# A change to a kernel

A Trainium2 kernel in raw Bass. Each change is traced through the code before it is run; then its result is given, and at the end why.

## The inputs

From the reference program:

~~~python
kernel_name = 'mk_seq_postln_d1_jaxref_r4_981e43'
~~~

The reference program's inputs, by name, type and shape:

~~~text
L0_attn_x: float32 [32, 512, 256]
L0_attn_W_attn: float32 [256, 512]
L0_attn_b_attn: float32 [512]
L0_attn_W_k2: float32 [256, 256]
L0_attn_b_k2: float32 [256]
L0_attn_W_proj: float32 [256, 256]
L0_attn_b_proj: float32 [256]
L0_ffn_router_indices: int32 [512, 2]
L0_ffn_routing_weights: float32 [512, 8]
L0_ffn_gate_up_proj: float32 [8, 256, 512]
L0_ffn_gate_up_proj_bias: float32 [8, 512]
L0_ffn_down_proj: float32 [8, 256, 256]
L0_ffn_down_proj_bias: float32 [8, 256]
~~~

## The kernel

This version passes the check below. Parts that the changes do not touch are left out, as marked.

~~~python
from contextlib import ExitStack
import numpy as np
# ... lines 3 to 8 stand in the diff
ACT = mybir.ActivationFunctionType
P = 128
HEADS, HEAD_DIM = 16, 16
GROUP = 4
GROUPS = HEADS // GROUP
# ... lines 14 to 34 stand in the diff
          (4, 9): ("k2", 0, 4), (5, 9): ("k2", 1, 5)}
N_PIECES = len(PIECES)
RING, KEY_DEPTH, MAX_DEPTH, JUNK = 6, 2, 3, 2
FFN_SLOTS = (3, 4, 5, 7, 8, 9)
def piece_ending(place, slot, ahead, batches):
    if (place, slot) not in PIECES:
        return None
# ... lines 42 to 53 stand in the diff
    assert (tokens, width) == (512, 256) and routed == tokens and inter == width and batches > 1
    end = UNITS * batches
    n_rows = experts * inter2 // P
    last = blocks - 1
    ctx = ExitStack()
    with ctx:
        def sb(name, shape, dt=F32):
            return ctx.enter_context(nc.sbuf_tensor(name, shape, dt))
        def ps(name, cols):
            return ctx.enter_context(nc.psum_tensor(name, [P, cols], F32))
        def sem(name):
            return ctx.enter_context(nc.semaphore(name))
        ident = sb("ident", [P, P])
        wq = sb("wq", [P, halves, 2 * halves, P])
        wk2 = sb("wk2", [P, halves, halves, P])
# ... lines 69 to 97 stand in the diff
        den = sb("den", [P, blocks, GROUP])
        rden = sb("rden", [P, blocks, GROUP])
        stats = sb("stats", [P, blocks, 6])
# ... lines 101 to 103 left out
        rstd = sb("rstd", [P, 5, blocks])
        shift = sb("shift", [P, blocks])
        x1_routed = sb("x1_routed", [P, blocks, width])
        score_t = [ps(f"score_t{i}", 512) for i in range(KEY_DEPTH)]
        score = [ps(f"score{i}", 512) for i in range(MAX_DEPTH)]
        out_t = ps("out_t", 512)
# ... lines 110 to 169 stand in the diff
        EXPERTS_FROM, PER_EXPERT = 10, 6
        n_steps = EXPERTS_FROM + PER_EXPERT * (experts + 1)
        step_times = [SLOTS * u + s for u in range(ffn_first, end) for s in FFN_SLOTS]
# ... lines 173 to 190 left out
        def unit_parts(unit):
            return unit // UNITS, unit % UNITS // GROUPS, unit % GROUPS
# ... lines 193 to 219 left out
        def take_stats(e, m, t, src):
            if t == 0 and m:
                e.wait_ge(s_aggr, m)
            e.bn_stats(stats[:, t, :], src[:, t, :]).then_inc(s_stats, 1)
        def aggregate(e, m):
            e.wait_ge(s_stats, blocks * (m + 1))
            if m:
                e.wait_ge(s_ln, 7 * m)
            for t in range(blocks):
                done = e.bn_aggr(mean_var[:, t, :], stats[:, t, :])
            done.then_inc(s_aggr, 1)
# ... lines 231 to 252 stand in the diff
                b = ahead + 1
                if (place, slot) == (5, 2) and 0 <= b < batches:
                    if b == 0:
                        e.wait_ge(s_const, 2)
                    else:
# ... lines 258 to 266 stand in the diff
                        e.wait_ge(s_apply, blocks)
# ... lines 268 to 294 stand in the diff
                    e.dma_start(out[b].rearrange("(t p) c -> p t c", p=P), resid[:, :, :]).then_inc(s_out, 16)
                if step_at.get(time) == LOADS:
                    e.wait_ge(s_key, SLOTS * last_batch)
                    e.dma_start(chosen_i, router_indices.rearrange("(t p) k -> p t k", p=P)).then_inc(s_fin, 16)
                    e.dma_start(route, routing_weights.rearrange("(t p) k -> p t k", p=P)).then_inc(s_fin, 16)
                    e.dma_start(down_b[0:experts, :], b_down).then_inc(s_fin, 16)
                    e.dma_start(up_b_rows[0:n_rows, :], b_up.rearrange("x (r p) -> (x r) p", p=P)).then_inc(s_fin, 16)
# ... lines 302 to 321 left out
        def _(e):
# ... lines 323 to 337 left out
            for time in times:
                unit, slot = divmod(time, SLOTS)
                place, ahead = unit % UNITS, unit // UNITS
                if 0 <= unit < end and slot % 2:
# ... lines 342 to 344 left out
                    e.wait_ge(s_exp, time + 1)
                    e.affine_select(out=view, in_=view, compare_op=ALU.is_ge, fill=0.0, base=-unit_parts(unit)[1],
                                    pattern=[[0, runs], [0, cut], [1, P]], channel_multiplier=-1).then_inc(s_mask, 1)
                if (place, slot) == (1, 5) and 0 <= ahead - 1 < batches:
                    wide = bass.AP(bias2[:, :].tensor, bias2[:, :].offset, [list(bias2[:, :].ap[0]), [0, blocks], [1, width]])
                    if ahead == 1:
# ... lines 351 to 366 stand in the diff
                    chans = slice(g * GROUP * HEAD_DIM, (g + 1) * GROUP * HEAD_DIM)
                    y = y_sum[b % 2][:, :, chans].rearrange("p t (h d) -> p t h d", d=HEAD_DIM)
                    e.wait_ge(s_normal, done + 1)
                    if a:
                        if g == 0:
                            e.wait_ge(s_value2, GROUPS * (b + 1))
                        e.tensor_tensor(y, y, y_second[g % 2][:, :, :, :], ALU.add).then_inc(s_added, 1)
# ... lines 374 to 399 left out
        def _(e):
            e.preload_act_table_set("natural_log_exp_and_others")
            for time in times:
                unit, slot = divmod(time, SLOTS)
                place, ahead = unit % UNITS, unit // UNITS
                if 0 <= unit < end:
                    pair = time // 2
# ... lines 407 to 414 stand in the diff
                for a, b in ((0, ahead + 1), (1, ahead)):
                    if (place, slot) == ((7, 0), (3, 0))[a] and 0 <= b < batches:
# ... lines 417 to 423 stand in the diff
                    kind, hf, b, n = piece
# ... lines 425 to 461 stand in the diff
                        guess_rstd(e, first_norm(b) + second)
                for second, at in ((0, ((4, 8), (5, 0), (5, 2), (5, 4))), (1, ((6, 8), (7, 0), (7, 2), (7, 4)))):
                    if (place, slot) in at and second <= b < batches:
# ... lines 465 to 490 left out
                if made and made[2] == 1:
                    n = halves * made[0] + made[1]
                    e.wait_ge(s_fsig, n + 1)
                    e.activation(sigm[n % 2], sigm[n % 2], ACT.Ln).then_inc(s_finv, 1)
                    e.wait_ge(s_finv, 2 * n + 1)
                    e.activation(sigm[n % 2], sigm[n % 2], ACT.Exp, scale=-1.0).then_inc(s_finv, 1)
            guess_rstd(e, NORMS - 1)
            for t in range(blocks):
                apply_norm(e, NORMS - 1, t, result, ffn)
# ... lines 500 to 507 stand in the diff
                for h in range(GROUP):
                    n, col = BANK_OF[h, kb]
                    pair = (SLOTS * unit + n) // 2
                    at = n % 2 * 512 + col + first - P * kb
                    if h == 0 or BANK_OF[h, kb][0] // 2 != BANK_OF[h - 1, kb][0] // 2:
                        e.wait_ge(s_mask, pair + 1)
                    done = e.matmul(out_t[32 * h:32 * h + 32, first:first + count], value[:, kb, GROUP * g + h, :],
                                    prob[pair % RING][:, at:at + count], start=start, stop=stop, skip_group_check=True)
                done.then_inc(s_pv, 1)
# ... lines 517 to 553 stand in the diff
                        e.wait_ge(s_value2, GROUPS * b + g + 1)
                    elif g == 0:
                        e.wait_ge(s_value1, b + 1)
                    if unit:
                        e.wait_ge(s_heads, unit)
# ... lines 559 to 564 left out
                    if slot == 2:
                        weigh(unit - 1, 2, 2 * P, 2 * P, stop=True)
                if slot == 5 and 0 <= unit - 1 < end:
                    e.wait_ge(s_heads, unit)
# ... lines 569 to 577 stand in the diff
                for c in range(halves):
                    piece = piece_ending(place, slot + 1 - c, ahead, batches)
# ... lines 580 to 589 stand in the diff
                                e.wait_ge(s_attended, 2 * ahead)
# ... lines 591 to 619 stand in the diff
                    for hf in range(halves):
# ... lines 621 to 627 stand in the diff
                                done = e.transpose(misc[:, t * P:(t + 1) * P], y_sum[b % 2][:, t, hf * P:(hf + 1) * P], ident[:, :])
                            done.then_inc(s_yt_pe, 1)
                    for pair in range(2):
                        for j in range(2):
                            if (place, slot) == (2 + pair, 3 + j):
# ... lines 633 to 639 stand in the diff
                                    done = e.matmul(misc[:, j * width:(j + 1) * width], y_t[:, c, t * P:(t + 1) * P], wp[:, c, :],
                                                    start=(c == 0), stop=(c == halves - 1))
                                if j:
                                    done.then_inc(s_proj, 1)
# ... lines 644 to 689 left out
                if made:
# ... lines 691 to 696 left out
                    if (ex, pair) != (0, 0):
                        e.wait_ge(s_facc, 2 * (2 * ex + pair))
                    for j in range(2):
                        t = 2 * pair + j
                        for c in range(halves):
                            done = e.matmul(banks[DOWN][:, j * width:(j + 1) * width], inner[ex % 2][:, c, t * P:(t + 1) * P],
                                            down_w[ex % 2][:, c, :], start=(c == 0), stop=(c == halves - 1))
# ... lines 704 to 728 stand in the diff
                if 0 <= unit + LEAD < end:
                    b, a, g = unit_parts(unit + LEAD)
                    number = time + SLOTS * LEAD
                    for i, (h, qb, col) in enumerate(MAX_BANKS[slot]):
                        head, n = GROUP * g + h, P * (qb + 1)
                        mask = mask_first[:, :] if a and qb == 0 else mask_rows[a][:, tokens - n:tokens]
                        count = MAX_BEFORE[SLOTS] * (unit + LEAD) + MAX_BEFORE[slot] + i
                        if i == 0:
                            e.wait_ge(s_qry, number + 1)
# ... lines 738 to 769 stand in the diff
                    sums = heads[:, :, :, HEAD_DIM]
                    chans = slice(g * GROUP * HEAD_DIM, (g + 1) * GROUP * HEAD_DIM)
                    y = y_sum[b % 2][:, :, chans].rearrange("p t (h d) -> p t h d", d=HEAD_DIM)
                    wide = bass.AP(rden[:, :, :].tensor, rden[:, :, :].offset,
                                   [list(rden[:, :, :].ap[0]), [GROUP, blocks], [1, GROUP], [0, HEAD_DIM]])
                    e.wait_ge(s_turned, unit)
                    if a:
                        e.tensor_scalar(den[:, :, :], sums, 1e-30, None, ALU.max).then_inc(s_den, 1)
# ... lines 778 to 860 left out
                if made and made[2] == 1:
# ... lines 862 to 865 left out
                        e.wait_ge(s_fdn, 2 * (ex - 1))
                    e.tensor_tensor(inner[ex % 2][:, fb, :], lift[n % 2], sigm[n % 2], ALU.mult).then_inc(s_finner, 1)
            e.wait_ge(s_facc, 4 * experts)
# ... lines 869 to 884 stand in the diff
    args.append(nc.dram_tensor("layer_out", shape, F32, kind="ExternalOutput").ap())
    build_layer(nc, *args)
    result = run_bass_kernel_spmd(nc, [arrays], core_ids=[0])
    return result.results[0]["layer_out"]
~~~

## The check

Each version is built for the chip and then run in the instruction-level simulator with its race detector on. The run must end, and the outputs must be finite and agree with the reference within bounds. A version can fail by a data race, a semaphore race, a deadlock, NaN or inf, wrong values, a read of memory that it has not written, or a refusal by the build. The simulator fills memory that was never written with NaN and refuses most reads of bytes that still belong to an earlier tile.

## Change 1, to the kernel above

~~~diff
--- before.py
+++ after.py
@@ -3,6 +3,7 @@
 import concourse.bass as bass
 from concourse import mybir
 F32 = mybir.dt.float32
+F32R = mybir.dt.float32r
 BF16 = mybir.dt.bfloat16
 I32 = mybir.dt.int32
 ALU = mybir.AluOpType
@@ -14,21 +15,22 @@
 UNITS = 2 * GROUPS
 SLOTS = 10
 LEAD = 5
-PARTS_Q = (0, 0, 1, 0, 2, 1)
-PARTS_K = (0, 1, 0, 2, 0, 1)
+HIGH, LOW = 0, 1
+PARTS_Q = (HIGH, HIGH, LOW)
+PARTS_K = (HIGH, LOW, HIGH)
 TERMS = len(PARTS_Q)
 SCORE_ROWS = TERMS * HEAD_DIM
-MAX_PARTS = 3
+MAX_PARTS = 2
+SIDES, SIDE = 2, 64
 MASKED = -1e30
 LN_EPS = 1e-5
 HUGE = 3e38
-TWO_ONES = np.array([0x3F803F80], np.uint32).view(np.float32).item()
 SWIGLU_ALPHA, LIMIT = 1.702, 7.0
 KEY_BANKS = [[(h, 0, 0)] for h in range(4)] + [[(h, 3, 0), (h, 1, 128)] for h in range(4)] + [
-    [(0, 2, 0), (1, 2, 256)], [(2, 2, 0), (3, 2, 256)]]
+    [(0, 2, 0), (2, 2, 256)], [(1, 2, 0), (3, 2, 256)]]
 BANK_OF = {(h, kb): (n, col) for n, parts in enumerate(KEY_BANKS) for h, kb, col in parts}
-MAX_BANKS = [[(h, 3, 0)] for h in range(4)] + [[(h, 2, 0), (h, 0, 384)] for h in range(4)] + [
-    [(0, 1, 0), (1, 1, 256)], [(2, 1, 0), (3, 1, 256)]]
+MAX_BANKS = [[(h, 3, 0)] for h in (1, 0, 3, 2)] + [[(h, 2, 0), (h, 0, 384)] for h in (1, 0, 3, 2)] + [
+    [(1, 1, 0), (3, 1, 256)], [(0, 1, 0), (2, 1, 256)]]
 MAX_BEFORE = [sum(len(b) for b in MAX_BANKS[:n]) for n in range(SLOTS + 1)]
 TRIANGLES = [(512, 2, 1), (512, 2, 1), (512, 2, 2), (512, 2, 2), (256, 4, 1)]
 PIECES = {(7, 9): ("k", 0, 0), (0, 9): ("q", 0, 1), (1, 9): ("k", 1, 2), (2, 9): ("q", 1, 3),
@@ -42,12 +44,13 @@
     kind, hf, turn = PIECES[place, slot]
     b = ahead + (2 if place == UNITS - 1 else 1)
     return (kind, hf, b, N_PIECES * b + turn) if 0 <= b < batches else None
-def build_layer(nc, x, w_attn, b_attn, w_k2, b_k2, w_proj, b_proj,
+def build_layer(nc, x, x_turned, w_attn, b_qk, w_k2, w_proj, b_proj,
                 router_indices, routing_weights, w_up, b_up, w_down, b_down, out):
     batches, tokens, width = x.shape
     blocks = tokens // P
     halves = width // P
-    heads_half = HEADS // halves
+    pairs = HEADS // SIDES
+    pairs_half = pairs // halves
     experts, _, inter2 = w_up.shape
     inter = inter2 // 2
     routed = router_indices.shape[0]
@@ -69,29 +72,29 @@
         wp = sb("wp", [P, halves, width])
         bias_qk = sb("bias_qk", [P, 3 * halves])
         bias2 = sb("bias2", [P, width])
-        stack_q = [sb(f"stack_q{i}", [P, HEADS, tokens], BF16) for i in range(2)]
-        stack_k = [sb(f"stack_k{i}", [P, HEADS, tokens], BF16) for i in range(2)]
-        stack_k2 = [sb(f"stack_k2{i}", [P, HEADS, tokens], BF16) for i in range(2)]
+        stacks_at = nc.sbuf_base
+        stack_q = [sb(f"stack_q{i}", [P, pairs, tokens], F32R) for i in range(2)]
+        stack_k = [sb(f"stack_k{i}", [P, pairs, tokens], F32R) for i in range(2)]
+        stack_k2 = [sb(f"stack_k2{i}", [P, pairs, tokens], F32R) for i in range(2)]
+        prob_at = nc.sbuf_base
         prob = [sb(f"prob{i}", [P, 1024]) for i in range(RING)]
+        ones = nc.alloc_sbuf_tensor_at("ones", [2 * MAX_PARTS, pairs, tokens], F32R, offset=prob_at)
         value1 = sb("value1", [P, blocks, HEADS, 32])
         value2 = sb("value2", [P, blocks, HEADS, 32])
-        x_in = [sb(f"x_in{i}", [P, blocks, width]) for i in range(2)]
+        x_in = sb("x_in", [P, blocks, width])
         x_next = sb("x_next", [P, blocks, width])
         resid = sb("resid", [P, blocks, width])
         y_sum = [sb(f"y_sum{i}", [P, blocks, width]) for i in range(2)]
         y_second = [sb(f"y_second{i}", [P, blocks, GROUP, HEAD_DIM]) for i in range(2)]
         y_t = sb("y_t", [P, halves, tokens])
-        x_t = sb("x_t", [P, halves, tokens])
+        x_t = [sb(f"x_t{i}", [P, halves, tokens]) for i in range(2)]
         heads_t = sb("heads_t", [P, tokens])
-        part_h = [sb(f"part_h{i}", [P, tokens], BF16) for i in range(2)]
-        part_m = [sb(f"part_m{i}", [P, tokens], BF16) for i in range(2)]
-        part_l = [sb(f"part_l{i}", [P, tokens], BF16) for i in range(2)]
-        part_r = [sb(f"part_r{i}", [P, tokens]) for i in range(2)]
-        max_cols = [sb(f"max_cols{i}", [P, 2, HEADS, blocks]) for i in range(2)]
-        neg_h = sb("neg_h", [64, P], BF16)
-        neg_m = sb("neg_m", [64, P], BF16)
-        neg_l = sb("neg_l", [64, P], BF16)
-        neg_r = sb("neg_r", [64, P])
+        part_f = [sb(f"part_f{i}", [P, tokens]) for i in range(2)]
+        part_h = [sb(f"part_h{i}", [P, tokens], F32R) for i in range(2)]
+        part_l = [sb(f"part_l{i}", [P, tokens], F32R) for i in range(2)]
+        max_cols = [sb(f"max_cols{i}", [P, 2, SIDES, pairs, blocks]) for i in range(2)]
+        neg_h = sb("neg_h", [64, P], F32R)
+        neg_l = sb("neg_l", [64, P], F32R)
         mask_rows = [sb(f"mask_rows{i}", [P, tokens], BF16) for i in range(2)]
         mask_first = sb("mask_first", [P, P], BF16)
         junk = [sb(f"junk{i}", [P, tokens], BF16) for i in range(JUNK)]
@@ -110,60 +113,54 @@
         misc = ps("misc", 512)
         turn = ps("turn", 512)
         s_weights, s_rows, s_next, s_resid, s_out = (sem(f"s_{n}") for n in ("weights", "rows", "next", "resid", "out"))
-        s_x = [sem(f"s_x{i}") for i in range(2)]
+        s_x, s_xt = sem("s_x"), [sem(f"s_xt{i}") for i in range(2)]
         s_stack = {(kind, hf): sem(f"s_stack_{kind}{hf}") for kind in ("q", "k", "k2") for hf in range(halves)}
         s_maxrow = [sem(f"s_maxrow{i}") for i in range(2)]
-        s_const, s_ones, s_sorted, s_bias_t, s_bias = (sem(f"s_{n}") for n in ("const", "ones", "sorted", "bias_t", "bias"))
-        s_key, s_qry, s_pv, s_turned, s_xt_pe, s_piece, s_yt_pe, s_proj, s_neg_pe = (
-            sem(f"s_{n}") for n in ("key", "qry", "pv", "turned", "xt_pe", "piece", "yt_pe", "proj", "neg_pe"))
-        s_exp, s_heads, s_xt, s_high, s_mid, s_yt, s_negh, s_negm, s_rstd, s_apply = (
-            sem(f"s_{n}") for n in ("exp", "heads", "xt", "high", "mid", "yt", "negh", "negm", "rstd", "apply"))
-        s_max, s_rest, s_negr, s_value1, s_den, s_rden, s_normal, s_attended, s_stats, s_aggr = (
-            sem(f"s_{n}") for n in ("max", "rest", "negr", "value1", "den", "rden", "normal", "attended", "stats", "aggr"))
-        s_mask, s_low, s_negl, s_value2, s_added, s_biased, s_ln = (
-            sem(f"s_{n}") for n in ("mask", "low", "negl", "value2", "added", "biased", "ln"))
+        s_const, s_ones, s_bias = (sem(f"s_{n}") for n in ("const", "ones", "bias"))
+        s_key, s_qry, s_pv, s_turned, s_piece, s_yt_pe, s_proj, s_neg_pe = (
+            sem(f"s_{n}") for n in ("key", "qry", "pv", "turned", "piece", "yt_pe", "proj", "neg_pe"))
+        s_exp, s_heads, s_full, s_yt, s_negh, s_rstd, s_apply = (
+            sem(f"s_{n}") for n in ("exp", "heads", "full", "yt", "negh", "rstd", "apply"))
+        s_max, s_negl, s_value1, s_den, s_rden, s_normal, s_attended, s_stats, s_aggr = (
+            sem(f"s_{n}") for n in ("max", "negl", "value1", "den", "rden", "normal", "attended", "stats", "aggr"))
+        s_mask, s_split, s_value2, s_added, s_biased, s_ln = (
+            sem(f"s_{n}") for n in ("mask", "split", "value2", "added", "biased", "ln"))
         s_fin, s_fbias = sem("s_fin"), sem("s_fbias")
         s_fup = [sem(f"s_fup{i}") for i in range(2)]
         s_fdown = [sem(f"s_fdown{i}") for i in range(2)]
         s_fturn, s_fcopy, s_coef, s_fadd, s_fgu, s_fgate, s_flift, s_fexp, s_fsig, s_finv, s_fglu, s_finner, s_fdn, s_facc = (
             sem(f"s_{n}") for n in ("fturn", "fcopy", "coef", "fadd", "fgu", "fgate", "flift", "fexp", "fsig", "finv",
                                     "fglu", "finner", "fdn", "facc"))
-        raw_attn = prob[0][:, :].rearrange("p (h n) -> p h n", h=halves)
-        raw_k2 = prob[1][:, 0:halves * width].rearrange("p (h n) -> p h n", h=halves)
-        raw_bias = prob[2][:, 0:width]
-        bias_rows = prob[3][0:3 * halves, 0:P]
-        bias_sorted = prob[3][0:3 * halves, P:2 * P]
-        WEIGHTS = 6 * 16
+        WEIGHTS = 5 * 16
         spare = batches % 2
         last_batch = UNITS * (batches - 1)
         ffn_first = last_batch + UNITS - LEAD
         banks = [score[i][:, :] for i in range(MAX_DEPTH)]
         GATE, UP, DOWN = range(3)
-        def in_stack(stack, first, shape):
-            n = int(np.prod(shape))
-            flat = stack[spare][:, :, :].rearrange("p h t -> p (h t)")[:, 2 * first:2 * (first + n)].bitcast(F32)
-            names = "abcd"[:len(shape)]
-            sizes = dict(zip(names, shape))
-            return flat.rearrange(f"p ({' '.join(names)}) -> p {' '.join(names)}", **sizes)
+        def over_stack(name, stack, first, shape, dt=F32):
+            at = stacks_at + (2 * stack + spare) * pairs * tokens * 4 + 4 * first
+            return nc.alloc_sbuf_tensor_at(name, [P, *shape], dt, offset=at)[:, :] if len(shape) == 1 else \
+                nc.alloc_sbuf_tensor_at(name, [P, *shape], dt, offset=at)[:, :, :]
+        Q, K, K2 = range(3)
         weight_cols = halves * (inter2 + width)
-        up_w = [in_stack(stack_k, i * weight_cols, (halves, inter2)) for i in range(2)]
-        down_w = [in_stack(stack_k, i * weight_cols + halves * inter2, (halves, width)) for i in range(2)]
-        x1_t = in_stack(stack_k, 2 * weight_cols, (halves, tokens))
-        gate = [in_stack(stack_q, (0 + i) * tokens, (tokens,)) for i in range(2)]
-        sigm = [in_stack(stack_q, (2 + i) * tokens, (tokens,)) for i in range(2)]
-        lift = [in_stack(stack_q, (4 + i) * tokens, (tokens,)) for i in range(2)]
-        ffn = in_stack(stack_q, 6 * tokens, (blocks, width))
-        inner = [in_stack(stack_k2, 2048 + halves * tokens * i, (halves, tokens)) for i in range(2)]
-        down_b = in_stack(stack_k2, 0, (width,))
-        up_b = in_stack(stack_k2, 256, (experts * inter2 // P,))
-        chosen = in_stack(stack_k2, 512, (blocks, 2))
-        same = in_stack(stack_k2, 528, (blocks, 2))
-        route = in_stack(stack_k2, 544, (blocks, experts))
-        coef = in_stack(stack_k2, 576, (blocks, experts))
-        coef_t = in_stack(stack_k2, 1024, (tokens,))
-        up_b_rows = in_stack(stack_k2, 1536, (P,))
-        chosen_i = in_stack(stack_k2, 1664, (blocks, 2)).bitcast(I32)
-        up_b_odd = in_stack(stack_k2, 1792, (n_rows,))
+        up_w = [over_stack(f"up_w{i}", K, i * weight_cols, (halves, inter2)) for i in range(2)]
+        down_w = [over_stack(f"down_w{i}", K, i * weight_cols + halves * inter2, (halves, width)) for i in range(2)]
+        x1_t = over_stack("x1_t", K, 2 * weight_cols, (halves, tokens))
+        gate = [over_stack(f"gate{i}", Q, (0 + i) * tokens, (tokens,)) for i in range(2)]
+        sigm = [over_stack(f"sigm{i}", Q, (2 + i) * tokens, (tokens,)) for i in range(2)]
+        lift = [over_stack(f"lift{i}", Q, (4 + i) * tokens, (tokens,)) for i in range(2)]
+        ffn = over_stack("ffn", Q, 6 * tokens, (blocks, width))
+        inner = [over_stack(f"inner{i}", K2, 2048 + halves * tokens * i, (halves, tokens)) for i in range(2)]
+        down_b = over_stack("down_b", K2, 0, (width,))
+        up_b = over_stack("up_b", K2, 256, (experts * inter2 // P,))
+        chosen = over_stack("chosen", K2, 512, (blocks, 2))
+        same = over_stack("same", K2, 528, (blocks, 2))
+        route = over_stack("route", K2, 544, (blocks, experts))
+        coef = over_stack("coef", K2, 576, (blocks, experts))
+        coef_t = over_stack("coef_t", K2, 1024, (tokens,))
+        up_b_rows = over_stack("up_b_rows", K2, 1536, (P,))
+        chosen_i = over_stack("chosen_i", K2, 1664, (blocks, 2), I32)
+        up_b_odd = over_stack("up_b_odd", K2, 1792, (n_rows,))
         gates_rows = up_b_rows[0:n_rows, :].rearrange("r (c two) -> r two c", two=2)
         result = x1_t.rearrange("p h (t c) -> p (h t) c", c=width)
         LOADS, X1_0, X1_1, UP_BIAS, COEF, DOWN_BIAS = 0, 2, 3, 4, 6, 8
@@ -231,22 +228,21 @@
         block = ctx.enter_context(nc.Block())
         @block.sync
         def _(e):
-            e.dma_start(raw_attn, w_attn.rearrange("(h p) n -> p h n", p=P)).then_inc(s_weights, 16)
-            e.dma_start(raw_k2, w_k2.rearrange("(h p) n -> p h n", p=P)).then_inc(s_weights, 16)
+            e.dma_start(x_t[0][:, :, :], x_turned[0].rearrange("(h p) t -> p h t", p=P)).then_inc(s_xt[0], 16)
+            e.dma_start(wq[:, :, :, :], w_attn.rearrange("(h p) (w n) -> p h w n", p=P, n=P)).then_inc(s_weights, 16)
+            e.dma_start(bias_qk[:, :], b_qk).then_inc(s_weights, 16)
+            e.dma_start(wk2[:, :, :, :], w_k2.rearrange("(h p) (w n) -> p h w n", p=P, n=P)).then_inc(s_weights, 16)
+            R, M = SCORE_ROWS, MAX_PARTS
+            e.wait_ge(s_ones, 2)
+            for side in range(SIDES):
+                for i in range(2):
+                    e.dma_start(stack_k[i][SIDE * side + R:SIDE * side + R + M, :, :].bitcast(F32), ones[0:M, :, :].bitcast(F32)).then_inc(s_rows, 16)
+                    e.dma_start(stack_k2[i][SIDE * side + R + M:SIDE * side + R + 2 * M, :, :].bitcast(F32), ones[0:M, :, :].bitcast(F32)).then_inc(s_rows, 16)
+                    e.dma_start(stack_k2[i][SIDE * side + R:SIDE * side + R + M, :, :].bitcast(F32), ones[M:2 * M, :, :].bitcast(F32)).then_inc(s_rows, 16)
+            e.dma_start(x_t[1][:, :, :], x_turned[1].rearrange("(h p) t -> p h t", p=P)).then_inc(s_xt[1], 16)
+            e.dma_start(x_in[:, :, :], x[0].rearrange("(t p) c -> p t c", p=P)).then_inc(s_x, 16)
             e.dma_start(wp[:, :, :], w_proj.rearrange("(h p) n -> p h n", p=P)).then_inc(s_weights, 16)
-            e.dma_start(raw_bias, b_proj.rearrange("(o n) -> o n", o=1).to_broadcast([P, width])).then_inc(s_weights, 16)
-            e.dma_start(prob[3][0:2 * halves, 0:P], b_attn.rearrange("(r p) -> r p", p=P)).then_inc(s_weights, 16)
-            e.dma_start(prob[3][2 * halves:3 * halves, 0:P], b_k2.rearrange("(r p) -> r p", p=P)).then_inc(s_weights, 16)
-            R, M = SCORE_ROWS, MAX_PARTS
-            ones = stack_k2[0][R + M:R + 2 * M, :, :]
-            e.wait_ge(s_ones, 1)
-            e.dma_start(stack_k[0][R:R + M, :, :], ones).then_inc(s_rows, 16)
-            e.dma_start(stack_k[1][R:R + M, :, :], ones).then_inc(s_rows, 16)
-            e.dma_start(stack_k2[1][R + M:R + 2 * M, :, :], ones).then_inc(s_rows, 16)
-            e.wait_ge(s_ones, 2)
-            e.dma_start(stack_k2[1][R:R + M, :, :], stack_k2[0][R:R + M, :, :]).then_inc(s_rows, 16)
-            for b in range(2):
-                e.dma_start(x_in[b][:, :, :], x[b].rearrange("(t p) c -> p t c", p=P)).then_inc(s_x[b], 16)
+            e.dma_start(bias2[:, :], b_proj.rearrange("(o n) -> o n", o=1).to_broadcast([P, width])).then_inc(s_weights, 16)
             for time in times:
                 unit, slot = divmod(time, SLOTS)
                 place, ahead = unit % UNITS, unit // UNITS
@@ -258,9 +254,13 @@
                         e.wait_ge(s_value2, GROUPS * b)
                     e.dma_start(x_next[:, 0:last, :], x[b, 1:1 + last * P, :].rearrange("(t p) c -> p t c", p=P)).then_inc(s_next, 16)
                     e.dma_start(x_next[0:P - 1, last, :], x[b, 1 + last * P:tokens, :]).then_inc(s_next, 16)
-                    if b + 2 < batches:
+                    if b + 1 < batches:
                         e.wait_ge(s_value1, b + 1)
-                        e.dma_start(x_in[b % 2][:, :, :], x[b + 2].rearrange("(t p) c -> p t c", p=P)).then_inc(s_x[b % 2], 16)
+                        e.dma_start(x_in[:, :, :], x[b + 1].rearrange("(t p) c -> p t c", p=P)).then_inc(s_x, 16)
+                b = ahead + 3
+                if (place, slot) == (6, 0) and 2 <= b < batches:
+                    e.wait_ge(s_piece, N_PIECES * (b - 1))
+                    e.dma_start(x_t[b % 2][:, :, :], x_turned[b].rearrange("(h p) t -> p h t", p=P)).then_inc(s_xt[b % 2], 16)
                 b = ahead - 1
                 if (place, slot) == (1, 0) and 0 <= b < batches:
                     if b == 1:
@@ -268,27 +268,31 @@
                     elif b > 1:
                         e.wait_ge(s_out, 16 * (b - 1))
                     e.dma_start(resid[:, :, :], x[b].rearrange("(t p) c -> p t c", p=P)).then_inc(s_resid, 16)
-                ended = time - 6
+                ended = time - 5
                 piece = piece_ending(ended // SLOTS % UNITS, ended % SLOTS, ended // SLOTS // UNITS, batches)
                 if piece:
                     kind, hf, b, n = piece
                     stack = {"q": stack_q, "k": stack_k, "k2": stack_k2}[kind][b % 2]
-                    parts = part_h[n % 2], part_m[n % 2], part_l[n % 2]
-                    e.wait_ge(s_low, n + 1)
+                    parts = part_h[n % 2], part_l[n % 2]
+                    e.wait_ge(s_split, 2 * n + 2)
                     if b >= 2:
                         reader = UNITS * (b - 2) + (0 if kind == "k" else GROUPS) + (hf + 1) * GROUPS // halves - 1
                         e.wait_ge(s_key, SLOTS * (reader + 1))
                     for term, part in enumerate(PARTS_Q if kind == "q" else PARTS_K):
-                        e.dma_start(stack[term * HEAD_DIM:(term + 1) * HEAD_DIM, hf * heads_half:(hf + 1) * heads_half, :],
-                                    parts[part][:, :]).then_inc(s_stack[kind, hf], 16)
+                        for side in range(SIDES):
+                            row = SIDE * side + term * HEAD_DIM
+                            e.dma_start(stack[row:row + HEAD_DIM, hf * pairs_half:(hf + 1) * pairs_half, :].bitcast(F32),
+                                        parts[part][SIDE * side:SIDE * (side + 1), :].bitcast(F32)).then_inc(s_stack[kind, hf], 16)
                 for a, b in ((0, ahead + 1), (1, ahead)):
                     if (place, slot) == ((7, 2), (3, 2))[a] and 0 <= b < batches:
                         e.wait_ge(s_negl, 2 * b + a + 1)
                         if b >= 2:
                             e.wait_ge(s_key, SLOTS * UNITS * (b - 1))
-                        for part, tile in enumerate((neg_h, neg_m, neg_l)):
-                            row = SCORE_ROWS + MAX_PARTS * a + part
-                            e.dma_start(stack_q[b % 2][row:row + 1, :, :], tile[:, :]).then_inc(s_maxrow[a], 16)
+                        for part, tile in enumerate((neg_h, neg_l)):
+                            for side in range(SIDES):
+                                row = SIDE * side + SCORE_ROWS + MAX_PARTS * a + part
+                                e.dma_start(stack_q[b % 2][row:row + 1, :, :].bitcast(F32),
+                                            tile[32 * side:32 * (side + 1), :].bitcast(F32)).then_inc(s_maxrow[a], 16)
                 b = ahead - 1
                 if (place, slot) == (7, 5) and 1 <= b < batches:
                     e.wait_ge(s_apply, blocks * (first_norm(b) + 2))
@@ -351,16 +355,17 @@
                         e.wait_ge(s_bias, 1)
                     e.wait_ge(s_resid, 16 * ahead)
                     e.tensor_tensor(resid[:, :, :], resid[:, :, :], wide, ALU.add).then_inc(s_biased, 1)
-                ended = time - 5
+                ended = time - 3
                 piece = piece_ending(ended // SLOTS % UNITS, ended % SLOTS, ended // SLOTS // UNITS, batches)
                 if piece:
                     n, i = piece[3], piece[3] % 2
-                    e.wait_ge(s_mid, n + 1)
-                    e.tensor_tensor(part_l[i][:, :], part_r[i][:, :], part_m[i][:, :], ALU.subtract).then_inc(s_low, 1)
-                for a, b in ((0, ahead + 1), (1, ahead)):
-                    if (place, slot) == ((7, 2), (3, 2))[a] and 0 <= b < batches:
-                        e.wait_ge(s_negm, 2 * b + a + 1)
-                        e.tensor_tensor(neg_l[:, :], neg_r[:, :], neg_m[:, :], ALU.subtract).then_inc(s_negl, 1)
+                    e.wait_ge(s_full, n + 1)
+                    if n >= 2:
+                        was, was_hf = [v[:2] for v in PIECES.values() if v[2] == (n - 2) % N_PIECES][0]
+                        e.wait_ge(s_stack[was, was_hf], 16 * TERMS * SIDES * ((n - 2) // N_PIECES + 1))
+                    e.tensor_copy(part_h[i][:, :], part_f[i][:, :]).then_inc(s_split, 1)
+                    e.wait_ge(s_split, 2 * n + 1)
+                    e.tensor_tensor(part_l[i][:, :], part_f[i][:, :], part_h[i][:, :].bitcast(F32), ALU.subtract).then_inc(s_split, 1)
                 done = unit - 2
                 if slot == 0 and 0 <= done < end:
                     b, a, g = unit_parts(done)
@@ -407,8 +412,6 @@
                     if slot % 2 == 0 and pair >= RING:
                         u, k = divmod(pair - RING, SLOTS // 2)
                         e.wait_ge(s_pv, GROUP * u + (1, 1, 3, 3, 4)[k])
-                    if time < RING and slot == 0:
-                        e.wait_ge(s_bias, 1)
                     e.wait_ge(s_key, time + 1)
                     e.activation(prob[pair % RING][:, slot % 2 * 512:slot % 2 * 512 + 512], score_t[time % KEY_DEPTH][:, :], ACT.Exp,
                                  scale=1.0 / np.sqrt(HEAD_DIM).item()).then_inc(s_exp, 1)
@@ -417,7 +420,7 @@
                         m = 2 * b + a
                         e.wait_ge(s_neg_pe, m + 1)
                         if m:
-                            e.wait_ge(s_maxrow[1 - a], 48 * (b + a))
+                            e.wait_ge(s_maxrow[1 - a], 16 * MAX_PARTS * SIDES * (b + a))
                         e.activation(neg_h[:, :], turn[0:64, 0:P], ACT.Copy, scale=-1.0).then_inc(s_negh, 1)
                 piece = piece_ending(place, slot, ahead, batches)
                 if piece:
@@ -425,37 +428,20 @@
                     column = {"q": hf, "k": halves + hf, "k2": 2 * halves + hf}[kind]
                     e.wait_ge(s_piece, n + 1)
                     if n >= 2:
-                        was, was_hf, turn_of = [v for v in PIECES.values() if v[2] == (n - 2) % N_PIECES][0]
-                        e.wait_ge(s_stack[was, was_hf], 16 * TERMS * ((n - 2) // N_PIECES + 1))
-                    e.activation(part_h[n % 2][:, :], misc[:, :], ACT.Identity, bias=bias_qk[:, column:column + 1]).then_inc(s_high, 1)
+                        e.wait_ge(s_split, 2 * (n - 1))
+                    e.activation(part_f[n % 2][:, :], misc[:, :], ACT.Identity, bias=bias_qk[:, column:column + 1]).then_inc(s_full, 1)
                 if slot == 3 and 0 <= unit - 1 < end:
                     e.wait_ge(s_pv, GROUP * unit)
                     if unit >= 2:
                         e.wait_ge(s_turned, unit - 1)
                     e.activation(heads_t[:, :], out_t[:, :], ACT.Copy).then_inc(s_heads, 1)
                 for hf in range(halves):
-                    if (place, slot) == ((7, 3), (7, 6))[hf] and 0 <= ahead + 2 < batches:
-                        b = ahead + 2
-                        e.wait_ge(s_xt_pe, halves * b + hf + 1)
-                        if b:
-                            e.wait_ge(s_piece, N_PIECES * b)
-                        e.activation(x_t[:, hf, :], misc[:, :], ACT.Copy).then_inc(s_xt, 1)
                     if (place, slot) == ((1, 3), (1, 6))[hf] and 0 <= ahead - 1 < batches:
                         b = ahead - 1
                         e.wait_ge(s_yt_pe, halves * b + hf + 1)
                         if b:
                             e.wait_ge(s_proj, 2 * b)
                         e.activation(y_t[:, hf, :], misc[:, :], ACT.Copy).then_inc(s_yt, 1)
-                ended = time - 5
-                piece = piece_ending(ended // SLOTS % UNITS, ended % SLOTS, ended // SLOTS // UNITS, batches)
-                if piece:
-                    n = piece[3]
-                    e.wait_ge(s_rest, n + 1)
-                    e.activation(part_m[n % 2][:, :], part_r[n % 2][:, :], ACT.Copy).then_inc(s_mid, 1)
-                for a, b in ((0, ahead + 1), (1, ahead)):
-                    if (place, slot) == ((7, 2), (3, 2))[a] and 0 <= b < batches:
-                        e.wait_ge(s_negr, 2 * b + a + 1)
-                        e.activation(neg_m[:, :], neg_r[:, :], ACT.Copy).then_inc(s_negm, 1)
                 b = ahead - 1
                 for second, at in ((0, (4, 5)), (1, (6, 5))):
                     if (place, slot) == at and second <= b < batches:
@@ -500,8 +486,6 @@
         @block.tensor
         def _(e):
             e.wait_ge(s_const, 11)
-            e.wait_ge(s_sorted, 1)
-            e.transpose(misc[:, 0:3 * halves], bias_sorted, ident[0:3 * halves, 0:3 * halves]).then_inc(s_bias_t, 1)
             def weigh(unit, kb, first, count, start=False, stop=False):
                 b, a, g = unit_parts(unit)
                 value = value2 if a else value1
@@ -517,37 +501,48 @@
             for time in times:
                 unit, slot = divmod(time, SLOTS)
                 place, ahead = unit % UNITS, unit // UNITS
-                if 0 <= unit < end:
+                here, later = 0 <= unit < end, 0 <= unit + LEAD < end
+                if here:
                     b, a, g = unit_parts(unit)
-                    keys = (stack_k2 if a else stack_k)[b % 2]
-                    rows = SCORE_ROWS + MAX_PARTS * (a + 1)
                     if slot == 0 and g == 0:
                         if unit == 0:
-                            e.wait_ge(s_rows, 64)
-                        e.wait_ge(s_maxrow[a], 48 * (b + 1))
+                            e.wait_ge(s_rows, 12 * 16)
+                        e.wait_ge(s_maxrow[a], 16 * MAX_PARTS * SIDES * (b + 1))
                     if time >= KEY_DEPTH:
                         e.wait_ge(s_exp, time - KEY_DEPTH + 1)
-                    for h, kb, col in KEY_BANKS[slot]:
-                        head, n = GROUP * g + h, tokens - P * kb
-                        done = e.matmul(score_t[time % KEY_DEPTH][:, col:col + n], keys[0:rows, head, kb * P:(kb + 1) * P],
-                                        stack_q[b % 2][0:rows, head, kb * P:tokens], start=True, stop=True)
-                    done.then_inc(s_key, 1)
-                if 0 <= unit + LEAD < end:
+                if later:
                     b, a, g = unit_parts(unit + LEAD)
-                    keys = (stack_k2 if a else stack_k)[b % 2]
                     number = time + SLOTS * LEAD
                     if slot == 0 and g % (GROUPS // halves) == 0:
                         hf = g * halves // GROUPS
-                        e.wait_ge(s_stack["q", hf], 16 * TERMS * (b + 1))
-                        e.wait_ge(s_stack["k2" if a else "k", hf], 16 * TERMS * (b + 1))
+                        e.wait_ge(s_stack["q", hf], 16 * TERMS * SIDES * (b + 1))
+                        e.wait_ge(s_stack["k2" if a else "k", hf], 16 * TERMS * SIDES * (b + 1))
                     if number >= MAX_DEPTH:
                         u, n = divmod(number - MAX_DEPTH, SLOTS)
                         e.wait_ge(s_max, MAX_BEFORE[SLOTS] * u + MAX_BEFORE[n + 1])
-                    for h, qb, col in MAX_BANKS[slot]:
-                        head, n = GROUP * g + h, P * (qb + 1)
-                        done = e.matmul(score[number % MAX_DEPTH][:, col:col + n], stack_q[b % 2][0:SCORE_ROWS, head, qb * P:(qb + 1) * P],
-                                        keys[0:SCORE_ROWS, head, 0:n], start=True, stop=True)
-                    done.then_inc(s_qry, 1)
+                for i in range(2):
+                    if here and i < len(KEY_BANKS[slot]):
+                        b, a, g = unit_parts(unit)
+                        h, kb, col = KEY_BANKS[slot][i]
+                        pair, side = divmod(GROUP * g + h, SIDES)
+                        rows = slice(SIDE * side, SIDE * side + SCORE_ROWS + MAX_PARTS * (a + 1))
+                        keys = (stack_k2 if a else stack_k)[b % 2]
+                        n = tokens - P * kb
+                        done = e.matmul(score_t[time % KEY_DEPTH][:, col:col + n], keys[rows, pair, kb * P:(kb + 1) * P],
+                                        stack_q[b % 2][rows, pair, kb * P:tokens], start=True, stop=True)
+                        if i == len(KEY_BANKS[slot]) - 1:
+                            done.then_inc(s_key, 1)
+                    if later and i < len(MAX_BANKS[slot]):
+                        b, a, g = unit_parts(unit + LEAD)
+                        h, qb, col = MAX_BANKS[slot][i]
+                        pair, side = divmod(GROUP * g + h, SIDES)
+                        rows = slice(SIDE * side, SIDE * side + SCORE_ROWS)
+                        keys = (stack_k2 if a else stack_k)[b % 2]
+                        n = P * (qb + 1)
+                        done = e.matmul(score[number % MAX_DEPTH][:, col:col + n], stack_q[b % 2][rows, pair, qb * P:(qb + 1) * P],
+                                        keys[rows, pair, 0:n], start=True, stop=True)
+                        if i == len(MAX_BANKS[slot]) - 1:
+                            done.then_inc(s_qry, 1)
                 if slot == 6 and 0 <= unit < end:
                     b, a, g = unit_parts(unit)
                     if a:
@@ -569,9 +564,9 @@
                     if unit >= 2:
                         e.wait_ge(s_normal, unit - 1)
                     if place == 0 and ahead < batches:
-                        e.wait_ge(s_negr, 2 * ahead + 1)
+                        e.wait_ge(s_negl, 2 * ahead + 1)
                     if place == 4:
-                        e.wait_ge(s_negr, 2 * ahead + 2)
+                        e.wait_ge(s_negl, 2 * ahead + 2)
                     for t in range(blocks):
                         done = e.transpose(turn[:, t * P:(t + 1) * P], heads_t[:, t * P:(t + 1) * P], ident[:, :])
                     done.then_inc(s_turned, 1)
@@ -580,10 +575,12 @@
                     if piece:
                         kind, hf, b, n = piece
                         if c == 0:
+                            if n == 0:
+                                e.wait_ge(s_weights, WEIGHTS)
                             if n % N_PIECES == 0:
-                                e.wait_ge(s_xt, halves * (b + 1))
+                                e.wait_ge(s_xt[b % 2], 16 * (b // 2 + 1))
                             if n:
-                                e.wait_ge(s_rest, n)
+                                e.wait_ge(s_full, n)
                             if place == 1 and ahead >= 1:
                                 e.wait_ge(s_yt, halves * ahead)
                             if place == 4 and ahead >= 1:
@@ -591,29 +588,15 @@
                             if place == 2 and ahead >= 1:
                                 e.wait_ge(s_attended, 2 * ahead - 1)
                         w = wk2[:, c, hf, :] if kind == "k2" else wq[:, c, hf + (0 if kind == "q" else halves), :]
-                        done = e.matmul(misc[:, :], w, x_t[:, c, :], start=(c == 0), stop=(c == halves - 1))
+                        done = e.matmul(misc[:, :], w, x_t[b % 2][:, c, :], start=(c == 0), stop=(c == halves - 1))
                         if c == halves - 1:
                             done.then_inc(s_piece, 1)
-                for hf in range(halves):
-                    if (place, slot) == ((7, 2), (7, 5))[hf] and 0 <= ahead + 2 < batches:
-                        b = ahead + 2
-                        if hf == 0:
-                            e.wait_ge(s_x[b % 2], 16 * (b // 2 + 1))
-                            if b:
-                                e.wait_ge(s_rest, N_PIECES * b)
-                            else:
-                                e.wait_ge(s_bias, 1)
-                        else:
-                            e.wait_ge(s_xt, halves * b + 1)
-                        for t in range(blocks):
-                            done = e.transpose(misc[:, t * P:(t + 1) * P], x_in[b % 2][:, t, hf * P:(hf + 1) * P], ident[:, :])
-                        done.then_inc(s_xt_pe, 1)
                 for a, b in ((0, ahead + 1), (1, ahead)):
                     if (place, slot) == ((7, 0), (3, 0))[a] and 0 <= b < batches:
                         e.wait_ge(s_max, MAX_BEFORE[SLOTS] * (UNITS * b + GROUPS * (a + 1)))
                         if unit >= 2:
                             e.wait_ge(s_normal, unit - 1)
-                        e.transpose(turn[0:64, 0:P], max_cols[b % 2][:, a, :, :].rearrange("p h q -> p (h q)"),
+                        e.transpose(turn[0:64, 0:P], max_cols[b % 2][:, a, :, :, :].rearrange("p s h q -> p (s h q)"),
                                     ident[:, :]).then_inc(s_neg_pe, 1)
                 b = ahead - 1
                 if 0 <= b < batches:
@@ -621,7 +604,7 @@
                         if (place, slot) == ((1, 2), (1, 5))[hf]:
                             if hf == 0:
                                 e.wait_ge(s_added, GROUPS * (b + 1))
-                                e.wait_ge(s_rest, min(N_PIECES * (b + 2) + 2, N_PIECES * batches))
+                                e.wait_ge(s_full, min(N_PIECES * (b + 2) + 2, N_PIECES * batches))
                             else:
                                 e.wait_ge(s_yt, halves * b + 1)
                             for t in range(blocks):
@@ -633,7 +616,7 @@
                                 t = 2 * pair + j
                                 if j == 0:
                                     e.wait_ge(s_yt, halves * (b + 1))
-                                    e.wait_ge(s_rest, min(N_PIECES * (b + 2) + 3 + pair, N_PIECES * batches))
+                                    e.wait_ge(s_full, min(N_PIECES * (b + 2) + 3 + pair, N_PIECES * batches))
                                     if pair:
                                         e.wait_ge(s_attended, 2 * b + 1)
                                 for c in range(halves):
@@ -704,25 +687,13 @@
                     done.then_inc(s_fdn, 1)
         @block.vector
         def _(e):
-            R = SCORE_ROWS
-            rows = lambda n: stack_k2[0][R:R + n, :, :].rearrange("p h t -> p (h t)").bitcast(F32)
-            e.memset(rows(2 * MAX_PARTS), TWO_ONES).then_inc(s_ones, 1)
+            e.memset(ones[0:2 * MAX_PARTS, :, :].bitcast(F32), 0.0).then_inc(s_ones, 1)
             e.wait_ge(s_ones, 1)
-            e.memset(rows(MAX_PARTS), 0.0).then_inc(s_ones, 1)
+            e.memset(ones[0:MAX_PARTS, :, :].bitcast(F32), 1.0).then_inc(s_ones, 1)
             e.wait_ge(s_const, 11)
             e.memset(mask_first[0:1, 0:1], 0.0)
             e.wait_ge(s_weights, WEIGHTS)
-            for piece in range(2 * halves):
-                e.tensor_copy(wq[:, :, piece, :].rearrange("p c (d h) -> p c d h", d=HEAD_DIM),
-                              raw_attn[:, :, piece * P:(piece + 1) * P].rearrange("p c (h d) -> p c d h", d=HEAD_DIM))
-            for hf in range(halves):
-                e.tensor_copy(wk2[:, :, hf, :].rearrange("p c (d h) -> p c d h", d=HEAD_DIM),
-                              raw_k2[:, :, hf * P:(hf + 1) * P].rearrange("p c (h d) -> p c d h", d=HEAD_DIM))
-            e.tensor_tensor(bias2[:, :], raw_bias, raw_bias, ALU.add)
-            e.tensor_copy(bias_sorted.rearrange("r (d h) -> r d h", d=HEAD_DIM),
-                          bias_rows.rearrange("r (h d) -> r d h", d=HEAD_DIM)).then_inc(s_sorted, 1)
-            e.wait_ge(s_bias_t, 1)
-            e.tensor_copy(bias_qk[:, :], misc[:, 0:3 * halves]).then_inc(s_bias, 1)
+            e.tensor_tensor(bias2[:, :], bias2[:, :], bias2[:, :], ALU.add).then_inc(s_bias, 1)
             for time in times:
                 unit, slot = divmod(time, SLOTS)
                 place, ahead = unit % UNITS, unit // UNITS
@@ -738,32 +709,22 @@
                         if count >= JUNK:
                             e.wait_ge(s_max, count - JUNK + 1)
                         e.tensor_tensor_reduce(junk[count % JUNK][:, 0:n], score[number % MAX_DEPTH][:, col:col + n], mask, 1.0, -3e38,
-                                               ALU.add, ALU.max, max_cols[b % 2][:, a, head, qb:qb + 1]).then_inc(s_max, 1)
+                                               ALU.add, ALU.max, max_cols[b % 2][:, a, head % SIDES, head // SIDES, qb:qb + 1]).then_inc(s_max, 1)
                 if (place, slot) == (5, 2) and 0 <= ahead + 1 < batches:
                     b = ahead + 1
-                    e.wait_ge(s_x[b % 2], 16 * (b // 2 + 1))
+                    e.wait_ge(s_x, 16 * (b + 1))
                     if b:
                         e.wait_ge(s_pv, GROUP * (UNITS * (b - 1) + GROUPS))
                     e.tensor_copy(value1[:, :, :, 0:HEAD_DIM],
-                                  x_in[b % 2][:, :, :].rearrange("p t (h d) -> p t h d", d=HEAD_DIM)).then_inc(s_value1, 1)
-                ended = time - 1
-                piece = piece_ending(ended // SLOTS % UNITS, ended % SLOTS, ended // SLOTS // UNITS, batches)
-                if piece:
-                    kind, hf, b, n = piece
-                    column = {"q": hf, "k": halves + hf, "k2": 2 * halves + hf}[kind]
-                    e.wait_ge(s_high, n + 1)
-                    if n >= 2:
-                        e.wait_ge(s_low, n - 1)
-                    e.scalar_tensor_tensor(out=part_r[n % 2][:, :], in0=misc[:, :], scalar=bias_qk[:, column:column + 1],
-                                           in1=part_h[n % 2][:, :], op0=ALU.add, op1=ALU.subtract).then_inc(s_rest, 1)
+                                  x_in[:, :, :].rearrange("p t (h d) -> p t h d", d=HEAD_DIM)).then_inc(s_value1, 1)
                 for a, b in ((0, ahead + 1), (1, ahead)):
                     if (place, slot) == ((7, 1), (3, 1))[a] and 0 <= b < batches:
                         m = 2 * b + a
                         e.wait_ge(s_negh, m + 1)
                         if m:
-                            e.wait_ge(s_negl, m)
-                        e.scalar_tensor_tensor(out=neg_r[:, :], in0=turn[0:64, 0:P], scalar=-1.0, in1=neg_h[:, :],
-                                               op0=ALU.mult, op1=ALU.subtract).then_inc(s_negr, 1)
+                            e.wait_ge(s_maxrow[1 - a], 16 * MAX_PARTS * SIDES * (b + a))
+                        e.scalar_tensor_tensor(out=neg_l[:, :], in0=turn[0:64, 0:P], scalar=-1.0, in1=neg_h[:, :].bitcast(F32),
+                                               op0=ALU.mult, op1=ALU.subtract).then_inc(s_negl, 1)
                 if slot == 6 and 0 <= unit - 1 < end:
                     b, a, g = unit_parts(unit - 1)
                     heads = turn[:, :].rearrange("p (t h w) -> p t h w", t=blocks, h=GROUP)
@@ -869,16 +830,26 @@
             for t in range(blocks):
                 take_stats(e, NORMS - 1, t, ffn)
             aggregate(e, NORMS - 1)
-NAMES = ["L0_attn_x", "L0_attn_W_attn", "L0_attn_b_attn", "L0_attn_W_k2", "L0_attn_b_k2", "L0_attn_W_proj",
+NAMES = ["L0_attn_x", "x_turned", "L0_attn_W_attn", "b_qk", "L0_attn_W_k2", "L0_attn_W_proj",
          "L0_attn_b_proj", "L0_ffn_router_indices", "L0_ffn_routing_weights", "L0_ffn_gate_up_proj",
          "L0_ffn_gate_up_proj_bias", "L0_ffn_down_proj", "L0_ffn_down_proj_bias"]
+def by_side(a):
+    lead, n = a.shape[:-1], a.shape[-1] // (HEADS * HEAD_DIM)
+    a = a.reshape(*lead, n, 2, HEADS // 4, SIDES, HEAD_DIM)
+    return np.moveaxis(a, -3, -1).reshape(*lead, -1)
 def kernel(**inputs):
     import concourse.bacc as bacc
     from concourse.bass_utils import run_bass_kernel_spmd
     nc = bacc.Bacc("TRN2", target_bir_lowering=False, num_devices=1)
+    laid = dict(inputs)
+    laid["x_turned"] = np.swapaxes(np.asarray(inputs["L0_attn_x"]), 1, 2)
+    laid["L0_attn_W_attn"] = by_side(np.asarray(inputs["L0_attn_W_attn"]))
+    laid["L0_attn_W_k2"] = by_side(np.asarray(inputs["L0_attn_W_k2"]))
+    rows = [by_side(np.asarray(inputs[n])).reshape(-1, P) for n in ("L0_attn_b_attn", "L0_attn_b_k2")]
+    laid["b_qk"] = np.concatenate(rows).T
     arrays, args = {}, []
     for name in NAMES:
-        a = np.ascontiguousarray(inputs[name])
+        a = np.ascontiguousarray(laid[name])
         arrays[name] = a
         args.append(nc.dram_tensor(name, a.shape, mybir.dt.from_np(a.dtype), kind="ExternalInput").ap())
     shape = arrays["L0_attn_x"].shape
~~~

### Trace

1. Hunks in order.
- Constants: three bf16 parts become two F32R parts. Two "sides" of 64 partitions appear, and KEY_BANKS and MAX_BANKS are reordered.
- Buffers: stacks are [P, 8, 512] F32R. `ones` lies over `prob`; x_in is single, x_t double; part_f is added, and part_m, part_r, neg_m and neg_r are dropped.
- Semaphores: s_full and s_split replace the high/mid/low/rest chain, negr and negm are dropped, and s_xt becomes a pair for the x_t loads. `over_stack` replaces `in_stack`.
- Sync: new loads, 12 row DMAs, per-side stack and max-row DMAs.
- GpSimd: splits part_f into part_h and part_l; its neg_l work goes.
- Scalar: writes part_f; its part_m, x_t and neg_m work goes.
- Tensor: interleaves key and max matmuls; its x transposes go.
- Vector: weight sorting goes; neg_l is computed directly.
- Host: x_turned, by_side, b_qk.

2. Startup. s_weights takes w_attn, bias_qk, w_k2, wp and bias2: 5 × 16 = 80 = WEIGHTS. Tensor waits 80 at n == 0, and Scalar reads bias_qk only after s_piece. Vector waits 80, doubles bias2 and increments s_bias; GpSimd waits s_bias 1 when `ahead == 1`. These orders hold.

3. `ones` is 8·512·4 = 16384 bytes, over prob0 to prob3. Could the first exp overwrite it under a DMA, now that Scalar's s_bias wait is gone? Exp waits s_key 1, and that matmul follows `e.wait_ge(s_rows, 12 * 16)`. The DMAs number 2 sides × 2 × 3 = 12, so all have finished.

4. Unwritten rows. SCORE_ROWS is 48. stack_k rows 48–49 get ones; stack_k2 gets zeros in 48–49 and ones in 50–51. stack_q rows 48+2a+part come from neg_h and neg_l. Keys read 50 rows for a=0 and 52 for a=1, with side 1 at 64. Every row read has a writer, under s_rows, s_stack or s_maxrow.

5. Layout. by_side places a column at side·64 + d·4 + pair within a half. The stack DMA takes 64 rows to [16, 4, 512], which is d then pair. Head = 2·pair + side, and `divmod(GROUP * g + h, SIDES)` agrees. max_cols flattens to 32·side + 4·pair + qb, matching `tile[32 * side:32 * (side + 1), :]`. The terms are hh, hl, lh. The values agree.

6. Row tiles. The Trainium skill's PSUM page warns that two row tiles may not write one bank at once. Slot 8 keys use heads 0 and 2, slot 9 heads 1 and 3; the max banks pair 1,3 and 0,2. One bank therefore holds one side, and key and max matmuls go to different banks. Reuse waits on s_exp or s_max.

7. Split chain. n=0: s_full 1, then s_split 1 and 2; sync waits 2. n=2: Scalar waits s_split 2 and GpSimd waits s_stack 96 = 16·3·2. Last n: same form. x_t reload for b waits s_piece 6(b−1), the last piece of b−2. The x_in reload waits s_value1 b+1. Nothing is open here, and no cycle of waits appears.

8. F32R operands. DMAs bitcast both ends to F32, so none casts. Compute writers of part_h, part_l, neg_h and neg_l output F32R. The Trainium skill does not say whether a builder objects to the bitcast copy. over_stack offsets end at 4096 words, exactly one stack.

9. Waits lost with the removed blocks, on bank `turn`. At (3,0) Tensor transposes max_cols into turn; Scalar reads it into neg_h; at (3,1) Vector reads it into neg_l after s_negh. At (3,5) Tensor writes turn again: `if slot == 5 and 0 <= unit - 1 < end`. Which line orders Vector's read before that write?
The s_negl waits there are only for place 0 and place 4. Place 3 waits s_heads ≥ unit and s_normal ≥ unit−1.
Before, Scalar at (3,2) did `e.wait_ge(s_negr, 2 * b + a + 1)` ahead of its heads copy at (3,3), so s_heads carried the order. GpSimd's neg_l at (3,2) carried it too, through s_mask. Both blocks are gone.

10. Could another path close it? In a middle batch, Tensor at (3,5) has `later` true and waits s_max for number − 3, the maxima that Vector issues at (3,2), after neg_l. Closed there. The (7,0) case is also closed, since b = ahead+1 < batches implies unit+5 < end.
In the last batch, unit = 8(batches−1)+3, so unit+5 = 8·batches = end and `later` is false. No s_max wait remains.

11. Remaining paths for that write.
- s_normal ≥ unit−1 is raised by Vector at (2,6), before (3,1).
- The projection at (3,3) waits s_attended 2b+1. In earlier batches Tensor waits for that same count at the (2,9) piece, before its (3,0) transpose, so Vector must raise it before neg_l.
- s_heads comes from Scalar, whose printed waits at (3,1) to (3,3) are on s_key, s_pv and s_turned, all Tensor's.
- s_mask comes from GpSimd, which waits s_exp; its printed s_normal wait at (3,0) is for an earlier unit.
- s_maxrow is waited at (4,0), and the s_negl wait at place 4 is later than the write.
- FFN begins at place 3, with X1_0 as step 2 at (3,5). Its tensor code is later in the iteration and partly left out, as are some GpSimd and Scalar lines.
No printed line orders the pair.

12. The bytes overlap: Vector reads turn[0:64, 0:128], and the head transposes write all of turn. This is an unordered PSUM read and write.

13. Forecast: startup, layout, row tiles and split counts hold. The fault met first is the unordered write of turn at (3,5) of the last batch against Vector's neg_l read, a data race. The doubt is a hidden wait in the omitted lines.

Verdict before the run: it fails with a data race (chance of passing: 36 in 100).

### Result

The version failed with a data race.

~~~text
PsumBankConflict: PSUM bank conflict (core 0): PE WRITE(turn) and the earlier DVE READ(turn) both use PSUM bank 7, partitions 0-31, and nothing orders them: the earlier instruction is DVE instruction #9449 and engine PE is only synchronized with DVE instructions through #9448.
Prior Instruction I-53457 : DVE TensorScalarPtr wait:S[s_maxrow0]>=2048 out=[dt.float32r@neg_l_set:[[128, 64], [1, 128]]] in=[dt.float32@turn_set:[[512, 64], [1, 128]], -1, dt.float32@neg_h_set:[[128, 64], [1, 128]]] op0=AluOpType.mult reverse0=False op1=AluOpType.subtract reverse1=False apply_transpose=False is_tensor_scalar_addr=False is_scalar_tensor_tensor=True is_tensor_tensor_scan=False negate_second_output=False  update:S[s_negl]++1
Current Instruction I-39381 :  PE Matmult wait:S[s_normal]>=250 out=[dt.float32@turn_set:[[512, 128], [1, 128]]] in=[dt.float32@ident_set:[[128, 128], [1, 128]], dt.float32@heads_t_set:[[512, 128], [1, 128]]] start_tensor_calc=True stop_tensor_calc=True is_transpose=True tile_size=(128, 128) tile_position=(0, 0) 
~~~

## Trying a fix

Steps 9 to 11 found this. The PE wait `s_normal>=250` fixes unit 251, place 3 of batch 31; the DVE wait `s_maxrow0>=2048` is 64·32, neg_l of that batch. The `s_negl` wait stands one unit late, so it moves to place 3.

~~~diff
--- before.py
+++ after.py
@@ -566,5 +566,5 @@
                     if place == 0 and ahead < batches:
                         e.wait_ge(s_negl, 2 * ahead + 1)
-                    if place == 4:
+                    if place == 3:
                         e.wait_ge(s_negl, 2 * ahead + 2)
                     for t in range(blocks):
~~~

At (3,5) the wait asks for 2·31 + 2 = 64, exactly the count that Vector's neg_l at (3,1) raises. That read needs only Tensor's (3,0) transpose, Scalar's neg_h and earlier row DMAs, so no cycle arises. Place 4 follows in Tensor's order, and (7,5) stays covered by s_max. The remaining risk is a second fault in the last batch or the partly left-out FFN code that this race hid. Chance of passing: 83 in 100.

The patched version passed the check.

The check confirms the order at the last batch's (3,5); no run was made on a chip. The patch cures the fault and gives up no part of the change. The place 4 transposes follow the moved wait in Tensor's order. The forecast's "needs only Tensor's (3,0) transpose, Scalar's neg_h and earlier row DMAs" is too narrow: Vector's earlier instructions, with their own waits, come first as well.

## Why change 1 failed

In the passing kernel, Scalar at (3,2) did `e.wait_ge(s_negr, 2 * b + a + 1)` before its heads copy at (3,3), so `s_heads` carried Vector's read of `turn` to Tensor.

The rule comes from the check's message and from the Trainium skill's PSUM page. By that page, an overlapping Tensor write and Vector read of one bank and quadrant raise an error and mostly give wrong read data. The results on a chip could therefore be wrong if the two overlap; this was not run.

The trace in hindsight. The trace's forecast was right. Steps 9 and 10 decided it: the lost `s_negr` wait, and `later` false in the last batch at 251 + 5 = 256.

Step 9's "GpSimd's neg_l at (3,2) carried it too, through s_mask" is false on the printed lines. The first mask after (3,2) is at (3,3), for unit 251's own pairs. The printed waits that lead into that unit's first `weigh` stand at slot 6 (the call itself is left out), after the (3,5) write.

Steps 11 and 13 left a hidden wait open in omitted lines. The message closes that: Tensor was synchronized only through DVE #9448, and the read is #9449. The trace named no second fault, and the patched version met none in the check.

To carry over. When a rewrite removes an engine's step, list which waits that step passed on to others through later semaphores. Then test each reuse of the memory that those waits guarded, here the PSUM bank of `turn`, in a middle batch and in the last one, where look-ahead waits such as the `later` one drop out.
